# A change to a kernel

A Trainium2 kernel in raw Bass. Each change is traced through the code before it is run; then its result is given, and at the end why.

## The inputs

From the reference program:

~~~python
kernel_name = 'mk_adaln_attn_ffn_d1_seqx_r8_6647e6'
~~~

The reference program's inputs, by name, type and shape:

~~~text
x: float32 [4, 256, 128]
fside_Bx1x1024x16_0: float32 [4, 1, 128, 16]
cond_1024: float32 [4, 128]
L0_cond_W: float32 [128, 128]
L0_cond_fc_bias: float32 [128]
L0_attn_Wq: float32 [128, 1024]
L0_attn_Wkv: float32 [128, 2048]
L0_attn_Wo: float32 [1024, 128]
L0_attn_bo: float32 [128]
L0_attn_rel_emb: float32 [129, 64]
L0_cond2_W_z: float32 [128, 128]
L0_cond2_U_z: float32 [128, 128]
L0_cond2_C_z: float32 [128, 128]
L0_cond2_b_z: float32 [128]
L0_cond2_W_r: float32 [128, 128]
L0_cond2_U_r: float32 [128, 128]
L0_cond2_C_r: float32 [128, 128]
L0_cond2_b_r: float32 [128]
L0_cond2_W: float32 [128, 128]
L0_cond2_U: float32 [128, 128]
L0_cond2_C: float32 [128, 128]
L0_cond2_b: float32 [128]
L0_ffn_gate_w: float32 [8, 128]
L0_ffn_w_gate: float32 [8, 64, 128]
L0_ffn_w_up: float32 [8, 64, 128]
L0_ffn_w_down: float32 [8, 128, 64]
~~~

## The kernel

This version passes the check below. Parts that the changes do not touch are left out, as marked.

~~~python
from contextlib import ExitStack
import concourse.bass as bass
from concourse import mybir
F32 = mybir.dt.float32
F16 = mybir.dt.float16
BF16 = mybir.dt.bfloat16
U32 = mybir.dt.uint32
ALU = mybir.AluOpType
ACT = mybir.ActivationFunctionType
B, T, D = 4, 256, 128
RANK = 16
HEADS, DH = 16, 64
PAIRS = HEADS // 2
INNER = HEADS * DH
POS = 64
RELS = 2 * POS + 1
SCALE = DH ** -0.5
EXPERTS, HID = 8, 64
LOWEST = 3.0e38
SPLIT = 4096.0
CT = 32
CHUNKS = T // CT
ROWS = CT * B
UNITS = CHUNKS * 4 * B
QUADS = UNITS // 4
EW = T + CT - 1
PITCH = EW + 1
E_RING, SKEW_RING, POS_RING, Q_RING, Z_RING = 3, 4, 12, 8, 3
LEAD = 22
PREP_LEAD = 32
PROJ_LAG = 17
WIDE = 60
FILLER = 512
TILES = B * T // 128
JOBS = (("q", 0, 0), ("q", 1, 1), ("rel", 0, 2), ("k", 0, 3), ("k", 1, 0), ("A", 0, 1), ("A", 1, 2), ("R", 0, 7), ("R", 1, 6),
        ("A", 2, 3), ("A", 3, 0), ("R", 2, 5), ("R", 3, 2), ("R", 4, 7), ("R", 5, 6),
        ("v", 0, 3), ("v", 1, 0), ("y", 0, 5), ("y", 1, 2), ("B", 0, 7), ("B", 1, 6), ("B", 2, 3), ("B", 3, 0))
SLOW_AT, FAST_AT, FAST_STEP = 190, 222, 5
FAST_PE = {0: (0, 1), 1: (2, 3), 2: (4, 5), 3: (6, 7), 4: (8,), 10: (19,), 11: (21,), 12: (23, 24), 13: (25, 27), 14: (28,)}
FAST_DVE = {1: (2,), 2: (4, 6), 3: (8,), 4: (11,), 6: (15,), 10: (17,)}
FAST_ACT = {2: (6,), 4: (10,), 5: (14,), 11: (22,), 12: (26,), 15: (30,)}
LAST_DVE = {1: (2,), 2: (4, 6), 3: (8,), 4: (10, 12), 6: (14, 16), 10: (18, 20)}
FAST_LEN = 16
F_BANKS = ((6, 7), (2, 3), (4, 5))
GM_WHOLE, AH_WHOLE = range(1, TILES - 1), range(1, TILES - 2)
def build(nc, x, side, cond, w_cond, fc_bias, wq, wkv, wo, bo, rel,
          w_z, u_z, c_z, b_z, w_r, u_r, c_r, b_r, w_c, u_c, c_c, b_c,
          gate_w, w_gate, w_up, w_down, out):
    with ExitStack() as ctx:
        def sb(name, shape, dt=F32):
            return ctx.enter_context(nc.sbuf_tensor(name, shape, dt))
        def sem(name):
            return ctx.enter_context(nc.semaphore(name))
        bank = [ctx.enter_context(nc.psum_tensor(f"bank{i}", [128, 512], F32)) for i in range(8)]
        skew = nc.dram_tensor("skew", (SKEW_RING, 128, 4, PITCH), F32, kind="Internal").ap()
        ident = sb("ident", [128, 128])
        flip = sb("flip", [128, 128])
        iota = sb("iota", [128, EXPERTS])
        zeros = sb("zeros", [128, 512], F16)
        x_nat = sb("x_nat", [128, B * T // 128, D])
        f_nat = sb("f_nat", [128, B, RANK])
        cond_nat = sb("cond_nat", [B, D])
        w_nat = sb("w_nat", [128, D])
# ... lines 64 to 85 left out
        wvT = sb("wvT", [128, PAIRS, D])
        qk = sb("qk", [128, HEADS, D])
        qr = sb("qr", [128, HEADS, RELS])
        vo = sb("vo", [128, HEADS, D])
        far = sb("far", [128, CHUNKS, HEADS])
# ... lines 91 to 107 left out
        trz = sb("trz", [128, 2, 2, B])
        st = {n: sb(n, [128, 2, WIDE if dt == F16 else B], dt) for n, dt in (
            ("hh", F32), ("q8", F32), ("b1", F16), ("b8", F32), ("b2", F16), ("z8", F32), ("g8", F32))}
        h0 = sb("h0", [128, 1, B])
# ... lines 112 to 128 left out
        ld = {n: sem(f"ld_{n}") for n in ("x", "cond", "rel", "wq", "wkv", "wo", "gru", "ffn")}
        consts, zeros_ok = sem("consts"), sem("zeros_ok")
        setup_pe, setup_act, setup_dve = sem("setup_pe"), sem("setup_act"), sem("setup_dve")
        job_pe, job_act, job_dve = sem("job_pe"), sem("job_act"), sem("job_dve")
        yc_ok, far_done, far_ok = sem("yc_ok"), sem("far_done"), sem("far_ok")
        vb_done, vb_ok, u_self, u_ok = sem("vb_done"), sem("vb_ok"), sem("u_self"), sem("u_ok")
        pr_done, fill_ok, fill_act = sem("pr_done"), sem("fill_ok"), sem("fill_act")
        e_act, e_dve, q_act, q_dve = sem("e_act"), sem("e_dve"), sem("q_act"), sem("q_dve")
        e_stored = [sem(f"e_stored{i}") for i in range(SKEW_RING)]
        pos_in = [sem(f"pos_in{i}") for i in range(POS_RING)]
# ... lines 139 to 149 left out
        gm_ok, th_ok, sg_ok, ah_ok, aT_ok, y_ok = (sem(n) for n in ("gm_ok", "th_ok", "sg_ok", "ah_ok", "aT_ok", "y_ok"))
# ... lines 151 to 153 left out
        yc2 = yc[:, :, :, :].rearrange("p c b t -> p c (b t)")
# ... lines 155 to 159 left out
        def job_heads(kind, a):
            if kind == "R":
                return [a % 2 + 2 * h for h in range(3 * (a // 2), min(PAIRS, 3 * (a // 2) + 3))]
            return [a % 2 + 2 * h for h in range(4 * (a // 2), 4 * (a // 2) + 4)]
        def job_move(copy, kind, a, src):
            if kind in ("q", "k", "v"):
                return copy({"q": wqT, "k": wkT, "v": wvT}[kind][:, 4 * a:4 * a + 4, :].rearrange("p u d -> p (u d)"), src[:, :])
            if kind == "rel":
                return copy(relT[:, 0:2 * POS], src[:, 0:2 * POS])
            if kind == "y":
                return copy(y_nat[:, 4 * a:4 * a + 4, :].rearrange("p u d -> p (u d)"), src[:, :])
            heads = job_heads(kind, a)
            n = RELS if kind == "R" else D
            return copy({"A": qk, "R": qr, "B": vo}[kind][:, heads[0]:heads[-1] + 1:2, :],
                        src[:, 0:n * len(heads)].rearrange("p (h d) -> p h d", d=n))
        def x_bank(duo):
            return bank[1] if duo < PREP_LEAD // 2 and duo % 2 else bank[4]
        def window(q):
            c0 = q // 4 * CT
            return max(0, c0 - CT), max(0, CT - c0), min(2 * POS, EW + CT - c0)
        def e_move(copy, duo):
            q, h = duo // 2, 2 * (duo % 2)
            at, k0, k1 = window(q)
            return copy(e_sb[:, q % E_RING, h:h + 2, at:at + k1 - k0],
                        x_bank(duo)[:, 0:256].rearrange("p (h k) -> p h k", h=2)[:, :, k0:k1])
        def fill_left(copy, q, h0_, h1):
            left = window(q)[0]
            return copy(e_sb[:, q % E_RING, h0_:h1, 0:left],
                        far[:, q // 4, 4 * (q % 4) + h0_:4 * (q % 4) + h1].unsqueeze(2).broadcast_to([128, h1 - h0_, left]))
        def fill_right(copy, q):
            right = EW - window(q)[0] - window(q)[2] + window(q)[1]
            return copy(e_sb[:, q % E_RING, :, EW - right:EW],
                        e_sb[:, q % E_RING, :, EW - right - 1:EW - right].broadcast_to([128, 4, right]))
        def q_move(copy, duo):
            q, h = duo // 2, 2 * (duo % 2)
            return copy(qp3[:, q % Q_RING, :, h:h + 2], x_bank(duo)[:, 256:512].rearrange("p (h n) -> p n h", h=2))
        def tiles_at(t, of):
            if SLOW_AT <= t < SLOW_AT + CT and not (of is FAST_DVE and t - SLOW_AT in (11, 15, 17)):
                yield 0, t - SLOW_AT
            for tau in range(1, TILES):
                step = t - (T if tau == TILES - 1 else FAST_AT + FAST_STEP * (tau - 1))
                for k in of.get(step, ()):
                    yield tau, k
        def upto(tau, half, whole):
            before = sum(1 if i in whole else 2 for i in range(tau))
            return before + (1 if tau in whole else half + 1)
        def f_bank(tau, j):
            return bank[F_BANKS[tau % 3][j]]
        def seed(copy, c, gate):
            return copy(pre(gate, c, 0, 128).rearrange("p (t b) -> p t b", b=B), vbias[:, gate:gate + 1, :].broadcast_to([128, CT, B]))
        def by_act(duo):
            return duo // 2 + 1 if duo < PREP_LEAD // 2 else duo + 1 - PREP_LEAD // 4
        def by_dve(duo):
            return min((duo + 1) // 2, PREP_LEAD // 4)
        def s_bank(n):
            return bank[7] if n < LEAD and n % 2 else bank[2]
        def t_bank(n):
            return bank[0] if n < LEAD - 1 and n % 2 else bank[3]
        def z_part(n):
            return bank[6][:, 256:384] if n < LEAD - 2 else bank[3][:, 256:384]
        def pre(gate, c, k, n=B):
            at = (256 if gate == 2 else 0) + c % 2 * 128 + k * B
            return bank[0 if gate == 0 else 1][:, at:at + n]
        @block.sync
        def _(sp):
# ... lines 225 to 237 left out
            def load_ffn():
                sp.dma_start(gate_nat[:, :], gate_w).then_inc(ld["ffn"], 16)
                for j, w_ in enumerate((w_gate, w_up)):
                    sp.dma_start(ffn_nat[:, j, :].rearrange("p (a d) -> p a d", a=4),
                                 w_.rearrange("e n d -> (e n) d").rearrange("(a p) d -> p a d", p=128)).then_inc(ld["ffn"], 16)
                sp.dma_start(ffn_nat[:, 2, :].rearrange("p (e n) -> p e n", e=EXPERTS),
                             w_down.rearrange("e d n -> d e n")).then_inc(ld["ffn"], 16)
            def skew_quad(q):
                sp.wait_ge(e_act, by_act(2 * q + 1))
                sp.wait_ge(e_dve, by_dve(2 * q + 1))
                sp.wait_ge(fill_ok, min(q + 1, PREP_LEAD // 4))
                if q >= PREP_LEAD // 4:
                    sp.wait_ge(fill_act, 2 * (q - PREP_LEAD // 4) + 2)
                for n in range(4 * (q - SKEW_RING), 4 * (q - SKEW_RING) + 4):
                    if n >= 0:
                        sp.wait_ge(pos_in[n % POS_RING], 16 * (n // POS_RING + 1))
                sp.dma_start(skew[q % SKEW_RING, :, :, 0:EW], e_sb[:, q % E_RING, :, 0:EW]).then_inc(e_stored[q % SKEW_RING], 16)
            def unskew_unit(n):
                q, b = n // 4, n % 4
                if b == 0:
                    sp.wait_ge(e_stored[q % SKEW_RING], 16 * (q // SKEW_RING + 1))
                if n >= POS_RING:
                    sp.wait_ge(s_ready, n - POS_RING + 1)
                src = skew[q % SKEW_RING]
                src = bass.AP(tensor=src.tensor, offset=src.offset + b * CT * 4 * PITCH + CT - 1,
                              ap=[[4 * PITCH - 1, CT], [PITCH, 4], [1, T]])
                sp.dma_start(pos[:, n % POS_RING, :], src).then_inc(pos_in[n % POS_RING], 16)
            def store(tau):
                sp.wait_ge(y_ok, tau + 1)
                sp.dma_start(out[:, tau * CT:(tau + 1) * CT, :].rearrange("b t d -> t b d"), y_out[:, :]).then_inc(stored, 16)
            for q in range(QUADS):
                skew_quad(q)
                for b in range(4):
                    unskew_unit(4 * q + b)
                if q == 4:
                    load_ffn()
            for tau in range(TILES):
                store(tau)
            sp.wait_ge(stored, 16 * TILES)
        @block.gpsimd
        def _(pool):
            pool.memset(ident[:, :], 0.0).then_inc(consts, 1)
            pool.memset(flip[:, :], 0.0).then_inc(consts, 1)
            pool.wait_ge(consts, 2)
            pool.affine_select(out=ident[:, :], in_=ident[:, :], compare_op=ALU.not_equal, fill=1.0,
                               base=0, pattern=[[-1, 128]], channel_multiplier=1).then_inc(consts, 1)
            pool.affine_select(out=flip[:, :], in_=flip[:, :], compare_op=ALU.not_equal, fill=1.0,
                               base=-127, pattern=[[1, 128]], channel_multiplier=1).then_inc(consts, 1)
            for e in range(EXPERTS):
                pool.memset(iota[:, e:e + 1], float(e))
            pool.memset(zeros[:, :], 0.0).then_inc(zeros_ok, 1)
            pool.wait_ge(setup_act, 6)
            for c in range(CHUNKS):
                pool.tensor_copy(yc[:, c, :, :], yT[:, :].rearrange("p (b t) -> p b t", b=B)[:, :, c * CT:(c + 1) * CT]).then_inc(yc_ok, 1)
            def fill(q):
                if q >= E_RING:
                    pool.wait_ge(e_stored[(q - E_RING) % SKEW_RING], 16 * ((q - E_RING) // SKEW_RING + 1))
                pool.wait_ge(e_act, by_act(2 * q + 1))
                pool.wait_ge(e_dve, by_dve(2 * q + 1))
                fill_right(pool.tensor_copy, q).then_inc(fill_ok, 1)
            for q in range(4):
                fill(q)
            pool.wait_ge(ld["gru"], 208)
            pool.tensor_copy(parts[:, 0, :], wu[:, 0, :]).then_inc(u_self, 1)
            pool.wait_ge(u_self, 1)
            pool.tensor_tensor(up32[:, :], wu[:, 0, :], parts[:, 0, :], ALU.subtract).then_inc(u_self, 1)
            pool.wait_ge(u_self, 2)
            pool.tensor_copy(parts[:, 1, :], up32[:, :]).then_inc(u_self, 1)
            pool.wait_ge(u_self, 3)
            pool.tensor_tensor(parts[:, 2, :], up32[:, :], parts[:, 1, :], ALU.subtract).then_inc(u_self, 1)
            for j in range(2):
                pool.tensor_scalar(u32[:, j, :], wu[:, j, :], 0.5 / SPLIT, None, ALU.mult).then_inc(u_ok, 1)
            pool.tensor_scalar(uc[:, :], wu[:, 2, :], 0.25 / SPLIT, None, ALU.mult).then_inc(u_ok, 1)
            pool.wait_ge(u_self, 4)
            pool.tensor_scalar(uw[:, :, :], parts[:, :, :], -0.25 / SPLIT, None, ALU.mult).then_inc(u_ok, 1)
            for q in range(4, PREP_LEAD // 4):
                fill(q)
        @block.tensor
        def _(pe):
            def mm(o, w_, x_, start=True, stop=True):
                return pe.matmul(o, w_, x_, start=start, stop=stop, skip_group_check=True)
            def free(j):
                at_bank = JOBS[j][2]
                for last in range(j):
                    if JOBS[last][2] == at_bank and last % 2 == 0:
                        pe.wait_ge(job_act, last // 2 + 1)
                    elif JOBS[last][2] == at_bank:
                        pe.wait_ge(job_dve, last // 2 + 1)
            def job(j):
                kind, a, at_bank = JOBS[j]
                o = bank[at_bank]
                free(j)
                if kind in ("q", "k", "v"):
                    w_ = wq_sb if kind == "q" else wkv_sb
                    at = (4 * a + (PAIRS if kind == "v" else 0)) * 128
                    for i in range(4):
                        ins = pe.transpose(o[:, i * 128:(i + 1) * 128], w_[:, at + i * 128:at + (i + 1) * 128], ident[:, :])
                elif kind == "rel":
                    ins = pe.transpose(o[:, 0:128], rel_nat[:, :, :].rearrange("p a d -> p (a d)"), flip[:, :])
                else:
                    for i in range(4):
                        ins = pe.transpose(o[:, i * 128:(i + 1) * 128], yT[:, (4 * a + i) * 128:(4 * a + i + 1) * 128], ident[:, :])
                ins.then_inc(job_pe, 1)
            def both_halves(j):
                kind, a, _ = JOBS[j]
                free(j)
                free(j + 1)
                heads = job_heads(kind, a)
                for i, even in enumerate(heads):
                    for e in range(2):
                        h, o, half = even + e, bank[JOBS[j + e][2]], slice(e * DH, e * DH + DH)
                        if kind == "A":
                            ins = mm(o[:, i * D:(i + 1) * D], wqT[half, h // 2, :], wkT[half, h // 2, :])
                        elif kind == "R":
                            ins = mm(o[:, i * RELS:(i + 1) * RELS], wqT[half, h // 2, :], relT[half, :])
                        else:
                            ins = mm(o[:, i * D:(i + 1) * D], wvT[half, h // 2, :], wo_sb[half, h // 2, :])
                        if i == len(heads) - 1:
                            ins.then_inc(job_pe, 1)
            pe.wait_ge(consts, 4)
            pe.wait_ge(ld["x"], 16)
            for s in range(2):
                for k in range(4):
                    ins = pe.transpose(bank[s][:, k * 128:(k + 1) * 128], x_nat[:, s * 4 + k, :], ident[:, :])
                ins.then_inc(setup_pe, 1)
            pe.wait_ge(ld["cond"], 64)
            pe.transpose(bank[2][:, 0:128], w_nat[:, :], ident[:, :])
            pe.transpose(bank[2][:, 128:128 + B], cond_nat[:, :], ident[0:B, 0:B]).then_inc(setup_pe, 1)
            for b in range(B):
                ins = pe.transpose(bank[3][0:RANK, b * 128:(b + 1) * 128], f_nat[:, b, :], ident[:, :])
            ins.then_inc(setup_pe, 1)
            pe.wait_ge(ld["wq"], 16)
            pe.wait_ge(setup_dve, 1)
            job(0)
            pe.wait_ge(setup_act, 2)
            for b in range(B):
                ins = mm(bank[5][:, b * 128:(b + 1) * 128], fT[:, b, :], fT[:, b, :])
            ins.then_inc(setup_pe, 1)
            pe.wait_ge(setup_dve, 2)
# ... lines 377 to 380 left out
            for b in range(B):
                mm(bank[7 - b][:, 0:T], mix[:, b, :], xT[:, b * T:(b + 1) * T]).then_inc(setup_pe, 1)
            pe.wait_ge(ld["wkv"], 16)
            job(3)
            job(4)
            pe.wait_ge(job_act, 3)
            pe.wait_ge(job_dve, 2)
            def prep(m):
                c, h, duo, e = m // HEADS, m % HEADS, m // 2, m % 2
                if e == 0:
                    before = duo - 2 if duo <= PREP_LEAD // 2 else duo - 1
                    if before >= 0 and (before % 2 == 0 or before >= PREP_LEAD // 2):
                        pe.wait_ge(e_act, by_act(before))
                        pe.wait_ge(q_act, by_act(before))
                    elif before >= 0:
                        pe.wait_ge(e_dve, by_dve(before))
                        pe.wait_ge(q_dve, by_dve(before))
                    if h == 0:
                        pe.wait_ge(yc_ok, c + 1)
                o = x_bank(duo)
                _, k0, k1 = window(m // 4)
                mm(o[:, e * 128 + k0:e * 128 + k1], yc2[:, c, :], qr[:, h, k0:k1])
                ins = mm(o[:, 256 + e * 128:256 + (e + 1) * 128], qk[:, h, :], yc2[:, c, :])
                if e == 1:
                    ins.then_inc(pr_done, 1)
            def scores(n):
                q, b = n // 4, n % 4
                pe.wait_ge(q_act, by_act(2 * q + 1))
                pe.wait_ge(q_dve, by_dve(2 * q + 1))
                if n >= 2:
                    pe.wait_ge(s_ready, n - 1 if n <= LEAD else n)
                mm(s_bank(n)[:, 0:T], qp2[:, q % Q_RING, b, :], yT[:, b * T:(b + 1) * T]).then_inc(s_done, 1)
            def transposes(n):
                pe.wait_ge(pn_ok, n + 1)
                if n < LEAD - 1 and n >= 2:
                    pe.wait_ge(pt_ok, n - 1)
                if n >= LEAD - 1:
                    pe.wait_ge(z_ok, n)
                for r in range(2):
                    ins = pe.transpose(t_bank(n)[:, r * 128:(r + 1) * 128], p_sb[:, n % 2, r * 128:(r + 1) * 128], ident[:, :])
                ins.then_inc(t_done, 1)
            def values(n):
                b = n % 4
                pe.wait_ge(pt_ok, n + 1)
                if n >= 1:
                    pe.wait_ge(z_ok, n)
                for r in range(2):
                    ins = mm(z_part(n), y_nat[:, 2 * b + r, :], pt_sb[:, n % 2, r * 128:(r + 1) * 128], start=(r == 0), stop=(r == 1))
                ins.then_inc(v_done, 1)
            def project(m):
                q, h = m // 4, m % HEADS
                if m % 4 == 0:
                    pe.wait_ge(z_ok, m + 4)
                if h == 0 and m:
                    pe.wait_ge(x1_ready, m // HEADS)
                mm(bank[5][:, 0:128], vo[:, h, :], z2[:, q % Z_RING, m % 4, :], start=(h == 0), stop=(h == HEADS - 1)).then_inc(pj_done, 1)
            both_halves(5)
            pe.wait_ge(setup_act, 4)
# ... lines 439 to 462 left out
            both_halves(21)
            for m in range(12, HEADS):
                prep(m)
            pe.wait_ge(yc_ok, CHUNKS)
            pe.wait_ge(job_act, 11)
            pe.wait_ge(job_dve, 9)
            for c in range(2, CHUNKS):
                ins = mm(bank[6][:, c * HEADS:(c + 1) * HEADS], yc2[:, c, :], qr[:, :, 2 * POS])
            ins.then_inc(far_done, 1)
            pe.wait_ge(ld["gru"], 208)
            for k in range(3):
                ins = mm(bank[5][:, 4 * k:4 * k + 4], wc[:, k, :], condT[:, :])
            ins.then_inc(vb_done, 1)
            pe.wait_ge(job_act, 12)
            pe.wait_ge(job_dve, 11)
            pe.wait_ge(far_ok, 1)
            for n in range(LEAD):
                if n == LEAD - 1:
                    pe.wait_ge(zeros_ok, 1)
                    pe.wait_ge(u_ok, 4)
                    pe.wait_ge(pt_ok, LEAD - 2)
                    pe.wait_ge(e_dve, PREP_LEAD // 4)
                    pe.wait_ge(q_dve, PREP_LEAD // 4)
                    for k in range(2):
                        ins = mm(bank[k][:, :], uw[:, 0, :], zeros[:, :])
                    ins.then_inc(bits_set, 1)
                scores(n)
                if n < PREP_LEAD - HEADS:
                    prep(HEADS + n)
                if n >= 2:
                    values(n - 2)
                if n >= 1:
                    transposes(n - 1)
                if n == 6:
                    pe.wait_ge(vb_ok, 1)
                if n >= 6:
                    project(n - 6)
            def filler(t=0):
                tau, free = (t - FAST_AT) // FAST_STEP, bank[4]
                if tau >= 1:
                    pe.wait_ge(gm_ok, upto(tau, 1, GM_WHOLE))
                    free = f_bank(tau, 0)
                mm(free[:, 0:FILLER], uw[:, 0, :], zeros[:, 0:FILLER])
            def gate_input(c, gate):
                mm(pre(gate, c, 0, 128), wx[:, gate, :], x1f[:, c * 128:(c + 1) * 128], start=False)
            pe.wait_ge(e_act, PREP_LEAD // 4)
            pe.wait_ge(q_act, PREP_LEAD // 4)
            for k in range(4):
                filler()
            pe.wait_ge(x1_ready, 1)
            pe.wait_ge(seed_ok, 1)
            pe.wait_ge(gru_init, 1)
            gate_input(0, 0)
            def weights(t):
                if t in (1, 3, 5, 7, 13, 15):
                    i = (1, 3, 5, 7, 13, 15).index(t)
                    j, half = i // 2, i % 2
                    if i == 0:
                        pe.wait_ge(ld["ffn"], 64)
                        pe.wait_ge(z_ok, LEAD - 2)
                        pe.wait_ge(s_ready, LEAD)
                    if i == 4:
                        pe.wait_ge(w_ok, 2)
                    for k in range(2 * half, 2 * half + 2):
                        ins = pe.transpose(bank[6 + j % 2][:, k * 128:(k + 1) * 128], ffn_nat[:, j, k * 128:(k + 1) * 128], ident[:, :])
                    ins.then_inc(w_done, 1)
                if t == 17:
                    pe.wait_ge(w_ok, 4)
                    pe.transpose(bank[7][:, 0:EXPERTS], gate_nat[:, :], ident[0:EXPERTS, 0:EXPERTS]).then_inc(w_done, 1)
            def tile_stage(tau, k):
                rows = slice(tau * 128, (tau + 1) * 128)
                f1, f2 = f_bank(tau, 0), f_bank(tau, 1)
                if k == 0:
                    pe.wait_ge(w_ok, 7)
                    pe.wait_ge(d8_ok, (tau + 1) * CT + 1)
                    if tau == 1:
                        pe.wait_ge(z_ok, UNITS)
                        pe.wait_ge(s_ready, UNITS)
                    if tau == 2:
                        pe.wait_ge(x1_ready, CHUNKS)
                    if tau >= 3:
                        pe.wait_ge(y_ok, tau - 2)
                    mm(f2[:, 0:EXPERTS], hf[:, rows], gateT[:, :]).then_inc(lg_done, 1)
                if 1 <= k < 5:
                    q = k - 1
                    if q == 0 and tau >= 3:
                        pe.wait_ge(aT_ok, 2 * tau - 4)
                    ins = mm(f1[:, q * 128:(q + 1) * 128], hf[:, rows], ffnT[:, 0, q * 128:(q + 1) * 128])
                    if q == 3:
                        ins.then_inc(g_done, 1)
                if 5 <= k < 9:
                    q = k - 5
                    if q == 0:
                        pe.wait_ge(lg_ok, tau + 1)
                    ins = mm(f2[:, q * 128:(q + 1) * 128], hf[:, rows], ffnT[:, 1, q * 128:(q + 1) * 128])
                    if q == 3:
                        ins.then_inc(u_done, 1)
                if k in (19, 21):
                    half = (k - 19) // 2
                    pe.wait_ge(ah_ok, upto(tau, half, AH_WHOLE))
                    for q in range(2 * half, 2 * half + 2):
                        ins = pe.transpose(f1[:, q * 128:(q + 1) * 128], sg[:, tau % 2, 2 * q:2 * q + 2, :].rearrange("p e n -> p (e n)"), ident[:, :])
                    ins.then_inc(at_done, 1)
                if k == 23:
                    pe.wait_ge(ah_ok, upto(tau, 1, AH_WHOLE))
                    mm(f2[:, 0:D], x1f[:, rows], ident[:, :], stop=False)
                if k in (24, 25, 27, 28):
                    q = (24, 25, 27, 28).index(k)
                    pe.wait_ge(aT_ok, 2 * tau + 1 + q // 2)
                    ins = mm(f2[:, 0:D], aT[:, q, :], ffnT[:, 2, q * 128:(q + 1) * 128], start=False, stop=(q == 3))
                    if q == 3:
                        ins.then_inc(y_done, 1)
            def between(t):
                s, late = (t - 1) // 2, list(tiles_at(t - 1, FAST_PE))[2:] if t > FAST_AT else []
                if t % 2 == 1 and LEAD + s < UNITS:
                    scores(LEAD + s)
                elif t and t % 2 == 0 and PREP_LEAD + s < UNITS:
                    prep(PREP_LEAD + s)
                elif t and not late:
                    if t % 2 == 0 and s == UNITS - PREP_LEAD:
                        pe.wait_ge(e_act, by_act(UNITS // 2 - 1))
                        pe.wait_ge(q_act, by_act(UNITS // 2 - 1))
                    filler(t)
                for tau, k in late:
                    tile_stage(tau, k)
            def beside(t):
                s, there = t // 2, 0
                if t % 2 == 0 and LEAD + s - 2 < UNITS:
                    values(LEAD + s - 2)
                    there += 2
                if t % 2 == 1:
                    if LEAD + s - 1 < UNITS:
                        transposes(LEAD + s - 1)
                        there += 1
                    if s == 0:
                        project(PROJ_LAG - 1)
                    if PROJ_LAG + s < UNITS:
                        project(PROJ_LAG + s)
                        there += 1
                if t < CT:
                    weights(t)
                for tau, k in list(tiles_at(t, FAST_PE))[:2]:
                    tile_stage(tau, k)
                    there += 1
                for _ in range(2 - there):
                    filler(t)
            for t in range(T):
                c, k = divmod(t, CT)
                now, before = t % 2, 1 - t % 2
                d8 = hist[:, t - 1:t, :] if t else h0[:, :, :]
                if k == CT - 1 and c + 1 < CHUNKS:
                    pe.wait_ge(x1_ready, c + 2)
                    pe.wait_ge(seed_ok, c + 2)
                    gate_input(c + 1, 0)
                between(t)
                pe.wait_ge(b1_ok, t + 1)
                for j in range(3):
                    mm(pre(0, c, k, WIDE), uw[:, j, :], st["b1"][:, before, :], start=False)
                pe.wait_ge(b2_ok, t + 1)
                for j in range(2):
                    mm(pre(0, c, k, WIDE), uw[:, j, :], st["b2"][:, before, :], start=False)
                pe.wait_ge(g8_ok, t + 1)
                mm(pre(0, c, k), u32[:, 0, :], st["g8"][:, before, :], start=False).then_inc(r_pre, 1)
                if k == CT - 1 and c + 1 < CHUNKS:
                    gate_input(c + 1, 1)
                if t == 0:
                    gate_input(c, 1)
                if k == 0:
                    gate_input(c, 2)
                pe.wait_ge(d8_ok, t + 1)
                mm(pre(1, c, k), u32[:, 1, :], d8, start=False).then_inc(z_pre, 1)
                beside(t)
                pe.wait_ge(q8_ok, t + 1)
                pe.wait_ge(tz_ok, t + 1)
                mm(pre(2, c, k), uc[:, :], st["q8"][:, now, :], start=False).then_inc(c_pre, 1)
            for t in range(T, T + FAST_LEN):
                for tau, k in tiles_at(t, FAST_PE):
                    tile_stage(tau, k)
        @block.scalar
        def _(act):
            act.dma_start(w_nat[:, :], w_cond).then_inc(ld["cond"], 16)
            act.dma_start(cond_nat[:, :], cond).then_inc(ld["cond"], 16)
            act.dma_start(cols[:, 0:1], col(fc_bias)).then_inc(ld["cond"], 16)
            act.dma_start(wq_sb[:, :], wq).then_inc(ld["wq"], 16)
            act.dma_start(wkv_sb[:, :], wkv).then_inc(ld["wkv"], 16)
            cp = lambda o, i: act.activation(o, i, ACT.Copy)
            def job(j):
                kind, a, at_bank = JOBS[j]
                act.wait_ge(job_pe, j + 1)
                job_move(cp, kind, a, bank[at_bank]).then_inc(job_act, 1)
            act.wait_ge(consts, 4)
            act.activation(act_pad[:, :], ident[:, 0:1], ACT.Gelu)
            act.wait_ge(setup_pe, 3)
            cp(wT[:, :], bank[2][:, 0:128]).then_inc(setup_act, 1)
# ... lines 657 to 665 left out
            def move_e(duo):
                q = duo // 2
                act.wait_ge(pr_done, duo + 1)
                if q >= E_RING:
                    act.wait_ge(e_stored[(q - E_RING) % SKEW_RING], 16 * ((q - E_RING) // SKEW_RING + 1))
                e_move(cp, duo).then_inc(e_act, 1)
            def move_q(duo):
                q = duo // 2
                act.wait_ge(pr_done, duo + 1)
                if q >= Q_RING:
                    act.wait_ge(s_done, 4 * (q - Q_RING) + 4)
                q_move(cp, duo).then_inc(q_act, 1)
            def fill(q, second):
                if not second:
                    act.wait_ge(e_stored[(q - E_RING) % SKEW_RING], 16 * ((q - E_RING) // SKEW_RING + 1))
                act.wait_ge(far_ok, 1)
                if window(q)[2] + window(q)[0] - window(q)[1] >= EW:
                    ins = fill_left(cp, q, 2 if second else 0, 4 if second else 2)
                elif second:
                    act.wait_ge(e_act, by_act(2 * q + 1))
                    ins = fill_right(cp, q)
                else:
                    ins = fill_left(cp, q, 0, 4)
                ins.then_inc(fill_act, 1)
            def exps(n):
                act.wait_ge(s_ready, n + 1)
                if n >= 2:
                    act.wait_ge(t_done, n - 1)
                act.activation(p_sb[:, n % 2, :], s_sb[:, n % 2, :], ACT.Exp, bias=nmax[:, n % 8:n % 8 + 1], scale=-1.0,
                               accum_out=rsum[:, n % 8:n % 8 + 1]).then_inc(p_ready, 1)
            def move_pt(n):
                act.wait_ge(t_done, n + 1)
                act.wait_ge(v_done, n - 1)
                cp(pt_sb[:, n % 2, :], t_bank(n)[:, 0:T]).then_inc(pt_ok, 1)
            def move_z(n):
                q, b = n // 4, n % 4
                act.wait_ge(v_done, n + 1)
                if b == 0 and q >= Z_RING:
                    act.wait_ge(pj_done, 4 * (q - Z_RING) + 4)
                cp(z_sb[:, q % Z_RING, :, b, :], z_part(n).rearrange("p (t h) -> p h t", h=4)).then_inc(z_ok, 1)
            def move_eq(duo):
                move_e(duo)
                move_q(duo)
# ... lines 709 to 721 left out
            for n in range(LEAD):
                exps(n)
                if n < PREP_LEAD - HEADS and n % 4 == 1:
                    move_e((HEADS + n) // 2)
                    move_q((HEADS + n) // 2)
# ... lines 727 to 732 left out
            ins.then_inc(seed_ok, 1)
            def tile_stage(tau, k):
                if k == 6:
                    act.wait_ge(top_ok, tau + 1)
                    act.activation(rw[:, tau % 3:tau % 3 + 1], top[:, tau % 3, 0:1], ACT.Tanh, scale=0.5).then_inc(rwt_ok, 1)
                if k in (10, 14):
                    half = (k - 10) // 4
                    act.wait_ge(gm_ok, upto(tau, half, GM_WHOLE))
                    if tau:
                        act.wait_ge(sg_ok, upto(tau - 1, 1, GM_WHOLE))
                    act.activation(th[:, 4 * half:4 * half + 4, :], gm[:, 4 * half:4 * half + 4, :], ACT.Tanh, scale=0.5).then_inc(th_ok, 1)
                if k in (22, 26):
                    half = (k - 22) // 4
                    act.wait_ge(at_done, 2 * tau + half + 1)
                    act.wait_ge(y_done, tau)
                    if half == 0:
                        act.wait_ge(at_done, 2 * tau + 2)
                    cp(aT[:, 2 * half:2 * half + 2, :].rearrange("p a n -> p (a n)"),
                       f_bank(tau, 0)[:, half * 256:(half + 1) * 256]).then_inc(aT_ok, 1)
                if k == 30:
                    act.wait_ge(y_done, tau + 1)
                    if tau:
                        act.wait_ge(stored, 16 * tau)
                    cp(y_out[:, :], f_bank(tau, 1)[:, 0:D]).then_inc(y_ok, 1)
            for t in range(T):
                (s, odd), (c, k) = divmod(t, 2), divmod(t, CT)
                if t and not odd and LEAD + s - 1 < UNITS:
                    exps(LEAD + s - 1)
                if odd:
                    if LEAD + s - 2 < UNITS:
                        move_z(LEAD + s - 2)
                    if s and s % 2 == 0 and PREP_LEAD + s - 1 < UNITS:
                        move_q((PREP_LEAD + s - 1) // 2)
                    if s % 4 == 3 and PREP_LEAD + s < UNITS:
                        fill((PREP_LEAD + s) // 4, False)
                    if s % 4 == 1 and PREP_LEAD // 4 < (PREP_LEAD + s) // 4 <= QUADS:
                        fill((PREP_LEAD + s) // 4 - 1, True)
                now = t % 2
                act.wait_ge(r_pre, t + 1)
                act.activation(trz[:, now, 0, :], pre(0, c, k), ACT.Tanh, scale=0.5).then_inc(tr_ok, 1)
                act.wait_ge(z_pre, t + 1)
                act.activation(trz[:, now, 1, :], pre(1, c, k), ACT.Tanh, scale=0.5).then_inc(tz_ok, 1)
                if odd and LEAD + s - 1 < UNITS:
                    move_pt(LEAD + s - 1)
                if not odd and s and s % 2 == 0 and PREP_LEAD + s - 1 < UNITS:
                    move_e((PREP_LEAD + s - 1) // 2)
                for tau, k_ in tiles_at(t, FAST_ACT):
                    tile_stage(tau, k_)
                act.wait_ge(c_pre, t + 1)
                act.activation(st["hh"][:, now, :], pre(2, c, k), ACT.Tanh).then_inc(hh_ok, 1)
            for t in range(T, T + FAST_LEN):
                for tau, k in tiles_at(t, FAST_ACT):
                    tile_stage(tau, k)
        @block.vector
        def _(dve):
            cp = dve.tensor_copy
            stt = dve.scalar_tensor_tensor
            def job(j):
                kind, a, at_bank = JOBS[j]
                dve.wait_ge(job_pe, j + 1)
                job_move(cp, kind, a, bank[at_bank]).then_inc(job_dve, 1)
            dve.wait_ge(setup_pe, 1)
            cp(xT[:, 0:512], bank[0][:, :]).then_inc(setup_dve, 1)
            dve.wait_ge(setup_pe, 3)
            cp(xT[:, 512:1024], bank[1][:, :])
            dve.wait_ge(setup_act, 1)
            cp(condT[:, :], bank[2][:, 128:128 + B]).then_inc(setup_dve, 1)
            dve.wait_ge(setup_dve, 2)
            dve.tensor_scalar(ybias[:, :], condT[:, :], cols[:, 0:1], None, ALU.add).then_inc(setup_dve, 1)
            dve.wait_ge(setup_pe, 5)
            for b in range(B):
                ins = stt(mix[:, b, :], bank[5][:, b * 128:(b + 1) * 128], 1.0 / (D * RANK), wT[:, :], ALU.mult, ALU.add)
            ins.then_inc(setup_dve, 2)
            job(1)
            for n, ok in (("b1", b1_ok), ("b2", b2_ok), ("g8", g8_ok)):
                dve.memset(st[n][:, :, :], 0.0).then_inc(ok, 1)
            dve.memset(h0[:, :, :], 0.0).then_inc(d8_ok, 1)
            dve.memset(pad[:, :], 0.0).then_inc(gru_init, 1)
            def move_eq(duo):
                q = duo // 2
                dve.wait_ge(pr_done, duo + 1)
                if q >= E_RING:
                    dve.wait_ge(e_stored[(q - E_RING) % SKEW_RING], 16 * ((q - E_RING) // SKEW_RING + 1))
                e_move(cp, duo).then_inc(e_dve, 1)
                q_move(cp, duo).then_inc(q_dve, 1)
            def sums(n):
                dve.wait_ge(s_done, n + 1)
                dve.wait_ge(pos_in[n % POS_RING], 16 * (n // POS_RING + 1))
                if n >= 2:
                    dve.wait_ge(p_ready, n - 1)
                dve.memset(pad[:, n % 2:n % 2 + 1], 0.0)
                dve.tensor_tensor_reduce(out=s_sb[:, n % 2, :], in0=s_bank(n)[:, 0:T], in1=pos[:, n % POS_RING, :], scale=-SCALE,
                                         scalar=LOWEST, op0=ALU.add, op1=ALU.min, accum_out=nmax[:, n % 8:n % 8 + 1]).then_inc(s_ready, 1)
            def normalize(n):
                dve.wait_ge(p_ready, n + 1)
                dve.reciprocal(rinv[:, n % 8:n % 8 + 1], rsum[:, n % 8:n % 8 + 1]).then_inc(rinv_ok, 1)
                dve.wait_ge(rinv_ok, n + 1)
                dve.tensor_scalar(p_sb[:, n % 2, :], p_sb[:, n % 2, :], rinv[:, n % 8:n % 8 + 1], None, ALU.mult).then_inc(pn_ok, 1)
            def move_pt(n):
                dve.wait_ge(t_done, n + 1)
                if n >= 2:
                    dve.wait_ge(v_done, n - 1)
                cp(pt_sb[:, n % 2, :], t_bank(n)[:, 0:T]).then_inc(pt_ok, 1)
            def residual(c):
                dve.wait_ge(pj_done, (c + 1) * HEADS)
                dve.wait_ge(ld["gru"], 208)
                stt(x1T[:, c * CT:(c + 1) * CT, :].rearrange("p t b -> p b t"), bank[5][:, 0:128].rearrange("p (b t) -> p b t", b=B),
                    cols[:, 1:2], xT[:, :].rearrange("p (b t) -> p b t", b=B)[:, :, c * CT:(c + 1) * CT],
                    ALU.add, ALU.add).then_inc(x1_ready, 1)
            def seed_r(c):
                return seed(cp, c, 0)
            def seed_zc(c):
                seed(cp, c, 1)
                return seed(cp, c, 2)
# ... lines 847 to 858 left out
            for k in range(3):
                ins = dve.tensor_scalar(vbias[:, k, :], bank[5][:, 4 * k:4 * k + 4], cols[:, 2 + k:3 + k], None, ALU.add)
            ins.then_inc(vb_ok, 1)
            for n in range(LEAD):
# ... lines 863 to 865 left out
                if n >= 1:
                    move_pt(n - 1)
                if n < PREP_LEAD - HEADS and n % 4 == 3:
                    move_eq((HEADS + n) // 2)
            residual(0)
            def weights(t):
                if t in (4, 6, 8, 10, 16, 18):
                    i = (4, 6, 8, 10, 16, 18).index(t)
                    j, half = i // 2, i % 2
                    part = slice(half * 256, half * 256 + 256)
                    dve.wait_ge(w_done, i + 1 + (1 - half))
                    dve.tensor_scalar(ffnT[:, j, part], bank[6 + j % 2][:, part], 0.5 if j == 2 else 0.5 / SPLIT, None, ALU.mult).then_inc(w_ok, 1)
                if t == 20:
                    dve.wait_ge(w_done, 7)
                    dve.tensor_scalar(gateT[:, :], bank[7][:, 0:EXPERTS], 0.5 / SPLIT, None, ALU.mult).then_inc(w_ok, 1)
            def tile_stage(tau, k):
                at = tau % 3
                f1, f2 = (f_bank(tau, j)[:, :].rearrange("p (e n) -> p e n", e=EXPERTS) for j in range(2))
                if k == 2:
                    dve.wait_ge(lg_done, tau + 1)
                    cp(lg[:, at, :], f_bank(tau, 1)[:, 0:EXPERTS]).then_inc(lg_ok, 1)
                if k == 4:
                    dve.wait_ge(lg_ok, tau + 1)
                    dve.memset(pad[:, 2:3], 0.0)
                    dve.max(top[:, at, :], lg[:, at, :]).then_inc(top_ok, 1)
                if k == 6:
                    dve.wait_ge(top_ok, tau + 1)
                    dve.memset(pad[:, 2:3], 0.0)
                    dve.max_index(idx[:, at, :], top[:, at, :], lg[:, at, :]).then_inc(idx_ok, 1)
                if k == 8:
                    dve.wait_ge(idx_ok, tau + 1)
                    cp(idxf[:, at:at + 1], idx[:, at, 0:1])
                    dve.wait_ge(rwt_ok, tau + 1)
                    dve.tensor_scalar(rw2[:, at:at + 1], rw[:, at:at + 1], 0.5, 0.5, ALU.mult, ALU.add).then_inc(idxf_ok, 1)
                    dve.wait_ge(idxf_ok, tau + 1)
                    dve.tensor_scalar(mask[:, at, :], iota[:, :], idxf[:, at:at + 1], rw2[:, at:at + 1], ALU.is_equal, ALU.mult).then_inc(mask_ok, 1)
                if k in (10, 11, 12):
                    part = slice(0, 8) if k == 11 else slice(2 * k - 20, 2 * k - 16)
                    n = part.stop - part.start
                    dve.wait_ge(mask_ok, tau + 1)
                    dve.wait_ge(g_done, tau + 1)
                    dve.tensor_tensor(gm[:, part, :], f1[:, part, :], mask[:, at, part].unsqueeze(2).broadcast_to([128, n, HID]),
                                      ALU.mult).then_inc(gm_ok, 1)
                if k in (14, 15, 16):
                    part = slice(0, 8) if k == 15 else slice(2 * k - 28, 2 * k - 24)
                    dve.wait_ge(th_ok, 2 * tau + part.stop // 4)
                    if tau >= 2:
                        dve.wait_ge(at_done, 2 * tau - 2)
                    stt(sg[:, tau % 2, part, :], th[:, part, :], 1.0, gm[:, part, :], ALU.add, ALU.mult).then_inc(sg_ok, 1)
                if k in (17, 18, 20):
                    part = slice(0, 8) if k == 17 else slice(2 * k - 36, 2 * k - 32)
                    dve.wait_ge(u_done, tau + 1)
                    dve.wait_ge(sg_ok, upto(tau, part.stop // 4 - 1, GM_WHOLE))
                    stt(sg[:, tau % 2, part, :], f2[:, part, :], rw2[:, at:at + 1], sg[:, tau % 2, part, :], ALU.mult,
                        ALU.mult).then_inc(ah_ok, 1)
# ... lines 921 to 962 left out
_INS = ['x', 'fside_Bx1x1024x16_0', 'cond_1024', 'L0_cond_W', 'L0_cond_fc_bias', 'L0_attn_Wq', 'L0_attn_Wkv', 'L0_attn_Wo',
# ... lines 964 to 966 left out
def kernel(**inputs):
# ... lines 968 to 973 left out
    for name in _INS:
        a = _np.ascontiguousarray(inputs[name])
        arrays[f"in_{name}"] = a
        args.append(nc.dram_tensor(f"in_{name}", a.shape, _mybir.dt.from_np(a.dtype), kind="ExternalInput").ap())
    out = nc.dram_tensor("out", (B, T, D), _mybir.dt.float32, kind="ExternalOutput").ap()
# ... lines 979 to 982 left out
~~~

## The check

Each version is built for the chip and then run in the instruction-level simulator with its race detector on. The run must end, and the outputs must be finite and agree with the reference within bounds. A version can fail by a data race, a semaphore race, a deadlock, NaN or inf, wrong values, a read of memory that it has not written, or a refusal by the build. The simulator fills memory that was never written with NaN and refuses most reads of bytes that still belong to an earlier tile. The race detector takes semaphore waits and drains, with what follows from them, as order. Queue order serves between TensorE's matmuls and transposes, except in the row-tile case below; on another engine it does not order a compute instruction's write after an earlier compute instruction's read, whatever the distance. It also counts as data races, when nothing orders them, two engines on one PSUM bank and 32-partition quadrant, reads included; two matmuls from different row tiles of one tiling mode into one bank and quadrant; and two Pool instructions in which different Q7 cores both read or both write the same 16 partitions, the cores being counted from each operand's start partition. A wait on an engine's compute instruction covers its earlier compute instructions. Most reads of SBUF or PSUM bytes last written under another tensor's name are refused, padding included.

## Change 1, to the kernel above

~~~diff
--- before.py
+++ after.py
@@ -35,12 +35,13 @@
 JOBS = (("q", 0, 0), ("q", 1, 1), ("rel", 0, 2), ("k", 0, 3), ("k", 1, 0), ("A", 0, 1), ("A", 1, 2), ("R", 0, 7), ("R", 1, 6),
         ("A", 2, 3), ("A", 3, 0), ("R", 2, 5), ("R", 3, 2), ("R", 4, 7), ("R", 5, 6),
         ("v", 0, 3), ("v", 1, 0), ("y", 0, 5), ("y", 1, 2), ("B", 0, 7), ("B", 1, 6), ("B", 2, 3), ("B", 3, 0))
-SLOW_AT, FAST_AT, FAST_STEP = 190, 222, 5
+SLOW_AT, FAST_AT, FAST_STEP = 186, 217, 5
 FAST_PE = {0: (0, 1), 1: (2, 3), 2: (4, 5), 3: (6, 7), 4: (8,), 10: (19,), 11: (21,), 12: (23, 24), 13: (25, 27), 14: (28,)}
 FAST_DVE = {1: (2,), 2: (4, 6), 3: (8,), 4: (11,), 6: (15,), 10: (17,)}
 FAST_ACT = {2: (6,), 4: (10,), 5: (14,), 11: (22,), 12: (26,), 15: (30,)}
 LAST_DVE = {1: (2,), 2: (4, 6), 3: (8,), 4: (10, 12), 6: (14, 16), 10: (18, 20)}
 FAST_LEN = 16
+AHEAD = 6
 F_BANKS = ((6, 7), (2, 3), (4, 5))
 GM_WHOLE, AH_WHOLE = range(1, TILES - 1), range(1, TILES - 2)
 def build(nc, x, side, cond, w_cond, fc_bias, wq, wkv, wo, bo, rel,
@@ -266,10 +267,13 @@
                 sp.wait_ge(y_ok, tau + 1)
                 sp.dma_start(out[:, tau * CT:(tau + 1) * CT, :].rearrange("b t d -> t b d"), y_out[:, :]).then_inc(stored, 16)
             for q in range(QUADS):
-                skew_quad(q)
+                if q < 2 or q > AHEAD:
+                    skew_quad(q)
+                if 1 <= q < AHEAD:
+                    skew_quad(q + 1)
                 for b in range(4):
                     unskew_unit(4 * q + b)
-                if q == 4:
+                if q == AHEAD:
                     load_ffn()
             for tau in range(TILES):
                 store(tau)
@@ -285,7 +289,6 @@
                                base=-127, pattern=[[1, 128]], channel_multiplier=1).then_inc(consts, 1)
             for e in range(EXPERTS):
                 pool.memset(iota[:, e:e + 1], float(e))
-            pool.memset(zeros[:, :], 0.0).then_inc(zeros_ok, 1)
             pool.wait_ge(setup_act, 6)
             for c in range(CHUNKS):
                 pool.tensor_copy(yc[:, c, :, :], yT[:, :].rearrange("p (b t) -> p b t", b=B)[:, :, c * CT:(c + 1) * CT]).then_inc(yc_ok, 1)
@@ -354,6 +357,9 @@
                             ins = mm(o[:, i * D:(i + 1) * D], wvT[half, h // 2, :], wo_sb[half, h // 2, :])
                         if i == len(heads) - 1:
                             ins.then_inc(job_pe, 1)
+            pe.wait_ge(zeros_ok, 1)
+            for k in range(9):
+                mm(bank[4][:, :], zeros[:, 0:128], zeros[:, :])
             pe.wait_ge(consts, 4)
             pe.wait_ge(ld["x"], 16)
             for s in range(2):
@@ -399,9 +405,11 @@
                         pe.wait_ge(yc_ok, c + 1)
                 o = x_bank(duo)
                 _, k0, k1 = window(m // 4)
-                mm(o[:, e * 128 + k0:e * 128 + k1], yc2[:, c, :], qr[:, h, k0:k1])
-                ins = mm(o[:, 256 + e * 128:256 + (e + 1) * 128], qk[:, h, :], yc2[:, c, :])
-                if e == 1:
+                if e == 0:
+                    mm(o[:, 0:256].rearrange("p (h k) -> p h k", h=2)[:, :, k0:k1], yc2[:, c, :], qr[:, h:h + 2, k0:k1])
+                else:
+                    for j in range(2):
+                        ins = mm(o[:, 256 + j * 128:256 + (j + 1) * 128], qk[:, h - 1 + j, :], yc2[:, c, :])
                     ins.then_inc(pr_done, 1)
             def scores(n):
                 q, b = n // 4, n % 4
@@ -478,7 +486,6 @@
             pe.wait_ge(far_ok, 1)
             for n in range(LEAD):
                 if n == LEAD - 1:
-                    pe.wait_ge(zeros_ok, 1)
                     pe.wait_ge(u_ok, 4)
                     pe.wait_ge(pt_ok, LEAD - 2)
                     pe.wait_ge(e_dve, PREP_LEAD // 4)
@@ -573,18 +580,23 @@
                     if q == 3:
                         ins.then_inc(y_done, 1)
             def between(t):
-                s, late = (t - 1) // 2, list(tiles_at(t - 1, FAST_PE))[2:] if t > FAST_AT else []
+                s, there = (t - 1) // 2, 0
                 if t % 2 == 1 and LEAD + s < UNITS:
                     scores(LEAD + s)
+                    there += 2
                 elif t and t % 2 == 0 and PREP_LEAD + s < UNITS:
                     prep(PREP_LEAD + s)
-                elif t and not late:
-                    if t % 2 == 0 and s == UNITS - PREP_LEAD:
-                        pe.wait_ge(e_act, by_act(UNITS // 2 - 1))
-                        pe.wait_ge(q_act, by_act(UNITS // 2 - 1))
-                    filler(t)
-                for tau, k in late:
-                    tile_stage(tau, k)
+                    there += 2
+                if t % 2 == 0 and s == UNITS - PREP_LEAD:
+                    pe.wait_ge(e_act, by_act(UNITS // 2 - 1))
+                    pe.wait_ge(q_act, by_act(UNITS // 2 - 1))
+                if t > FAST_AT:
+                    for tau, k in list(tiles_at(t - 1, FAST_PE))[1:]:
+                        tile_stage(tau, k)
+                        there += 1
+                if t:
+                    for _ in range(2 - there):
+                        filler(t)
             def beside(t):
                 s, there = t // 2, 0
                 if t % 2 == 0 and LEAD + s - 2 < UNITS:
@@ -601,10 +613,11 @@
                         there += 1
                 if t < CT:
                     weights(t)
-                for tau, k in list(tiles_at(t, FAST_PE))[:2]:
+                late = t >= FAST_AT
+                for tau, k in list(tiles_at(t, FAST_PE))[:1 if late else None]:
                     tile_stage(tau, k)
                     there += 1
-                for _ in range(2 - there):
+                for _ in range((1 if late else 2) - there):
                     filler(t)
             for t in range(T):
                 c, k = divmod(t, CT)
@@ -791,6 +804,7 @@
                 kind, a, at_bank = JOBS[j]
                 dve.wait_ge(job_pe, j + 1)
                 job_move(cp, kind, a, bank[at_bank]).then_inc(job_dve, 1)
+            dve.memset(zeros[:, :], 0.0).then_inc(zeros_ok, 1)
             dve.wait_ge(setup_pe, 1)
             cp(xT[:, 0:512], bank[0][:, :]).then_inc(setup_dve, 1)
             dve.wait_ge(setup_pe, 3)
~~~

### Trace

1. The hunks in diff order.
   - (a) `SLOW_AT` 190→186 and `FAST_AT` 222→217; `AHEAD = 6` is new.
   - (b) Sync: order of `skew_quad` calls, and where `load_ffn` runs.
   - (c) Pool loses `memset(zeros)` with its `zeros_ok`.
   - (d) PE gains a `zeros_ok` wait and nine matmuls into bank 4 at the start.
   - (e) `prep` makes one two-head qr matmul on its even call and two qk matmuls on its odd call (bank 4, or bank 1 early).
   - (f) The later `zeros_ok` wait goes.
   - (g) `between` pads with up to two fillers and takes late stages from index 1.
   - (h) `beside` takes one stage when `t >= FAST_AT`, and pads accordingly.
   - (i) DVE gains the zeros memset.

2. (c), (d), (f), (i): who writes `zeros` before the first read? `dve.memset(zeros[:, :], 0.0).then_inc(zeros_ok, 1)` is now the first DVE instruction and waits on nothing. PE does `pe.wait_ge(zeros_ok, 1)` before `mm(bank[4][:, :], zeros[:, 0:128], zeros[:, :])`. The operands are fp16 from SBUF, 128 stationary columns and 512 moving, filling one 2 KiB bank with `start=True`. The removed wait is subsumed, since it sat later on the same PE queue. Later uses of bank 4 by PE follow in its order, as the Trainium skill's TensorE page states that matmuls start and complete in program order. This closes.

3. (b): is every quad skewed once, in order? q=0 gives skew 0. q=1 gives skew 1, then skew 2. q=2..5 give skew 3..6. q=6 gives none, and q≥7 gives skew q.
   - Does skew 4 (at q=3) stall? It waits for the `pos_in` of units 0..3, issued at q=0, and for duos 8 and 9, whose preps are 16..19 at n=0..3 of the LEAD loop. Scores for n=0..3 need only quad 0.
   - Skew 6 needs preps 24..27, at n=8..11. Unskew 20 comes behind it and is first needed by `sums(20)`.
   - The `E_RING` waits need `e_stored` of q−3, which was issued earlier.
   No cycle appears here.

4. (e): with h even, `o[:, 0:256]` viewed as two heads of 128 and sliced `k0:k1` matches `qr[:, h:h + 2, k0:k1]`. That is at most 256 columns, inside one bank. `pr_done` still rises once per duo, after both products, and is what the movers wait for. The odd head of qr is now read on the even call. Some early preps and their waits are left out, but the R jobs come in even/odd pairs over the same head pairs (0..5, 6..11, 12..15), so a pair is not split across groups. No fault shows.

5. (g), bank 4 drain: the last prep, 127, has s=95 in `between`, at t=192. At t=194, s=96, so the wait on `by_act(63)` = 63+1−8 = 56 is met by ACT's `move_e` at t=192 and `move_q` at t=193. Fillers begin after that wait: at t=193 `between` issues scores (`there` = 2), and `beside` has transposes and a projection. This closes.

6. (a), start of the fast tiles: tile tau (1..6) starts at 217+5(tau−1), so 217, 222, 227, 232, 237, 242; tile 7 starts at 256.
   - Tile 1 waits `z_ok` 128. ACT's last `move_z` is at t=215 (22+107−2=127), before 217.
   - Tile 2 at t=222 waits `x1_ready` 8, and the last projection is at t=221. The DVE slot of `residual(7)` lies in the left-out lines 921–962, so this point stays undecided. It is needed by t=223 in any case, for `gate_input(7, 0)`.

7. (a) with `filler`: is its tile index still in range? `tau, free = (t - FAST_AT) // FAST_STEP, bank[4]`, then `pe.wait_ge(gm_ok, upto(tau, 1, GM_WHOLE))` for tau ≥ 1.
   - Before the change, the last t=255 gave (255−222)//5 = 6.
   - t=222 now gives tau 1: `upto(1,1)` = 2+1 = 3, supplied by tile 1's k=11 at DVE t=221. Good.
   - t=247 gives tau 6: `upto(6,1)` = 2+5+1 = 8, supplied by tile 6 at 242+4 = 246. Good.
   - t=252 gives (252−217)//5 = 7. Tile 7 is not in `GM_WHOLE` = range(1, 7), so `upto(7,1)` = 2+6+2 = 10.

8. Is a filler issued at t=252? In `between(252)`, s=125: t is even, and PREP_LEAD+125 = 157 is not below 128, so `there` = 0. `tiles_at(251, FAST_PE)`: tile 5 is at step 14, giving (28,); tile 6 is at step 9 and tile 4 at step 19, giving none. The list is [(5, 28)], and `[1:]` is empty. So `range(2 - there)` issues two calls of `filler(252)`, and the first puts `wait_ge(gm_ok, 10)` on the PE queue.

9. Can `gm_ok` reach 10 from elsewhere? Tiles 0..6 give 2+6 = 8. The ninth and tenth come from tile 7, whose DVE stage does `dve.wait_ge(g_done, tau + 1)` = 8. `g_done` 8 is incremented by tile 7's k=4 on PE, at tail step 258, behind the blocked wait on the same in-order PE queue. PE waits for DVE and DVE waits for PE. The left-out DVE lines cannot break this: the printed `g_done` wait stands before the `gm_ok` increment, and tile 7's only PE slots are in the tail. PE stops before the `r_pre` of t=252, so the recurrence on ACT and DVE stops as well.

10. `AH_WHOLE` = range(1, 6) with tile 6: its step 10 was t=257, in the tail, and is now t=252, inside the recurrence. `upto(6,1)` = 2+5+2 = 9 expects two halves from tile 6. If the left-out DVE loop uses `FAST_DVE` for t<T, as the constants suggest, step 10 gives (17,) and only one increment, so PE's k=21 at t=253 would wait too. This is a second hang, reached later.

11. (h), end of the loop: at t=255 tile 6 is at step 13, `(25, 27)`. `beside(255)` runs k=25 only. The remainder was meant for `between(256)`, which is never called, because the tail starts with `tiles_at(256)`. Stage k=27 (q=2 of the down projection) would be lost and tile 6's output wrong. This too lies after the stop at t=252.

12. Weighing: the filler wait at t=252 is certain on every schedule and rests on printed lines. The ah count and the lost k=27 come after it. Before it, the warm-up, skew order and paired prep close as far as printed, with `residual(7)`'s slot unseen; if that slot is too late, it would also stall PE. The forecast is a deadlock: PE waits for `gm_ok` 10 while DVE needs `g_done` 8 from PE.

Verdict before the run: it deadlocks (chance of passing: 2 in 100).

### Result

The version deadlocked.

~~~text
DeadlockException: Deadlock detected!
simulate(): machine quiescent with 33 timeline(s) still parked — deadlock:
  core 0 I-10009: parked on SemWait { wait: SyncWait { sync_type: semaphore, id: 161, ant_name: Some("r_pre"), wait_mode: sem_ge_imm, wait_value: Some(253), wait_reg: None }, receive_overhead_ns: 8 }
  core 0 I-15359: parked on SemWait { wait: SyncWait { sync_type: semaphore, id: 164, ant_name: Some("tr_ok"), wait_mode: sem_ge_imm, wait_value: Some(253), wait_reg: None }, receive_overhead_ns: 11 }
  core 0 I-15464: parked on SemWait { wait: SyncWait { sync_type: semaphore, id: 96, ant_name: Some("barrier_Pool_Activation_PE_DVE_SP_gather"), wait_mode: sem_ge_imm, wait_value: Some(4), wait_reg: None }, receive_overhead_ns: 8 }
  core 0 I-628: parked on SemWait { wait: SyncWait { sync_type: semaphore, id: 192, ant_name: Some("y_ok"), wait_mode: sem_ge_imm, wait_value: Some(6), wait_reg: None }, receive_overhead_ns: 0 }
  core 0 I-6771: parked on SemWait { wait: SyncWait { sync_type: semaphore, id: 187, ant_name: Some("gm_ok"), wait_mode: sem_ge_imm, wait_value: Some(10), wait_reg: None }, receive_overhead_ns: 29 }
[cut]
~~~

## Trying a fix

Steps 7 to 9 found it: PE is parked on `gm_ok` 10, ACT on `r_pre` 253, DVE on `tr_ok` 253; the message is cut. Fillers from t=252 need another guard and bank. The slips of steps 10 and 11, `AH_WHOLE` and stage 27, are mended too.

~~~diff
--- before.py
+++ after.py
@@ -44,5 +44,5 @@
 AHEAD = 6
 F_BANKS = ((6, 7), (2, 3), (4, 5))
-GM_WHOLE, AH_WHOLE = range(1, TILES - 1), range(1, TILES - 2)
+GM_WHOLE, AH_WHOLE = range(1, TILES - 1), range(1, TILES - 1)
 def build(nc, x, side, cond, w_cond, fc_bias, wq, wkv, wo, bo, rel,
           w_z, u_z, c_z, b_z, w_r, u_r, c_r, b_r, w_c, u_c, c_c, b_c,
@@ -507,6 +507,9 @@
             def filler(t=0):
                 tau, free = (t - FAST_AT) // FAST_STEP, bank[4]
+                if tau == TILES - 1:
+                    pe.wait_ge(aT_ok, 2 * tau - 4)
+                elif tau >= 1:
+                    pe.wait_ge(gm_ok, upto(tau, 1, GM_WHOLE))
                 if tau >= 1:
-                    pe.wait_ge(gm_ok, upto(tau, 1, GM_WHOLE))
                     free = f_bank(tau, 0)
                 mm(free[:, 0:FILLER], uw[:, 0, :], zeros[:, 0:FILLER])
@@ -614,5 +617,5 @@
                 if t < CT:
                     weights(t)
-                late = t >= FAST_AT
+                late = FAST_AT <= t < T - 1
                 for tau, k in list(tiles_at(t, FAST_PE))[:1 if late else None]:
                     tile_stage(tau, k)
~~~

From t=252 fillers go to bank 2 after `aT_ok` 10, when tile 4's copies have left it and before tile 7 fills it; ACT supplies that at t=244. Bank 6 would lose tile 6's transposes. `beside(255)` now runs stages 25 and 27. The `ah_ok` count of 8 for tile 6 likely matches the left-out DVE loop; that loop is the main risk. Chance of passing: 87 in 100.

The patched version passed the check.

The run confirms the three hunks together; none was tested alone, and the patched version was not run on a chip. The patch gives the fillers from t=252 another guard but not another bank: `f_bank(7, 0)` was bank 2 before the patch as well. The patch cures the fault and keeps the change's earlier starts. It gives up the one-stage limit of `beside` at t=255, where stage 27 could instead run just before the tail loop. Naming DVE as the waiter on `tr_ok`, and the one `ah_ok` increment from tile 6, were guesses at left-out lines.

## Why change 1 failed

The deciding rule comes from the code: PE's queue waits inside `filler`, and `gm_ok` can pass 8 only through tile 7, whose matmuls stand later on that queue. With `FAST_AT` at 222 the index stopped at (255−222)//5 = 6. A chip would be harmed too: the semaphore can never reach 10, since the Trainium skill's TensorE page has matmuls start in program order.

The trace in hindsight. The trace reached the real cause. Steps 7, 8 and 9 decided it, and they hold.

Step 6 left the slot of `residual(7)` open; the run reached t=252, past `gate_input(7, 0)` at t=223, so it did not stall.

The second hang in step 10 rested on the left-out DVE loop and was never reached by a run; the patched version widens `AH_WHOLE` to tiles 1 to 6, and its pass agrees with that step's reading of the loop. The lost k=27 of step 11 was not reached either; the patched version issues it in `beside(255)`.

To carry over. When a schedule start is moved earlier, recompute at the loop's last trips every index derived from it and every wait count built on that index, and check that the increments awaited neither come from nor depend on instructions later on the waiting queue.
